# A change to a kernel

A Trainium2 kernel in raw Bass. Each change is traced through the code before it is run; then its result is given, and at the end why.

## The inputs

The reference program's inputs, by name, type and shape:

~~~text
L0_attn_x: float32 [2, 1024, 128]
L0_attn_Wq: float32 [128, 128]
L0_attn_Wk: float32 [128, 128]
L0_attn_Wv: float32 [128, 128]
L0_attn_Wo: float32 [128, 128]
L0_attn_lq1: float32 [4]
L0_attn_lk1: float32 [4]
L0_attn_lq2: float32 [4]
L0_attn_lk2: float32 [4]
L0_attn_rms_w: float32 [8]
L0_ffn_W_r: float32 [128, 128]
L0_ffn_W_k: float32 [128, 128]
L0_ffn_W_v: float32 [128, 128]
L0_ffn_mu_r: float32 [128]
L0_ffn_mu_k: float32 [128]
~~~

## The kernel

This version passes the check below. Parts that the changes do not touch are left out, as marked.

~~~python
import math
from contextlib import ExitStack
import concourse.bass as bass
from concourse import mybir
F32 = mybir.dt.float32
BF16 = mybir.dt.bfloat16
ALU = mybir.AluOpType
ACT = mybir.ActivationFunctionType
AX = mybir.AxisListType
P = 128
BANK = 512
HEADS = 16
D = P // HEADS // 2
VW = 2 * D
SUBS = 4
PAIR = 2
HALF = 256
STRIP = 32
VPAD = STRIP // 2
LAMBDA_INIT = 0.8 - 0.6 * math.exp(-0.3 * 12)
RMS_EPS = 1e-5
LN_EPS = 1e-5
NEG = -1e30
TERMS = [(0, 1), (0, 2), (0, 0), (1, 0), (2, 0), (1, 1)]
# ... lines 25 to 27 left out
MAX_UNITS = [
# ... lines 29 to 38 left out
NU = len(MAX_UNITS)
MSLOTS = 4
# ... lines 41 to 52 left out
FIRST_HALF = 3
# ... lines 54 to 56 left out
BLOCKS_OF = [(0, 3), (1, 2)]
def sum_pieces(k):
    pieces = []
    for c, kb, col, w in QUADS[k]:
        first = 4 - w // P
        for ab, own in enumerate(BLOCKS_OF):
            blocks = [q for q in own if q >= first]
            if blocks:
                cols = [col + P * (q - first) for q in blocks]
                pieces.append((c, kb, ab, 2 - len(blocks), cols))
# ... lines 67 to 75 stand in the diff
MAXIMA_SLOT = ex_slot(MAXIMA_AT, 1) + 1
RING = ex_slot(NQ - 1, 1) + 1
assert RING % EX_BANKS == 0
TILE_AT = {ex_slot(b, i): 2 * b + i for b in range(NQ) for i in range(2)}
def wait(eng, sem, value):
    if isinstance(value, int) and value <= 0:
        return
    eng.wait_ge(sem, value)
def build(nc, x, Wq, Wk, Wv, Wo, lq1, lk1, lq2, lk2, rms_w, W_r, W_k, W_v, mu_r, mu_k, out):
    B, S, _ = x.shape
    NB = S // P
    NT = B * NB
    NCH = NT * P // BANK
    GPB = 2 * HEADS // SUBS
    NG = B * GPB
    NSUB = NG * SUBS
    NPAIR = NSUB // PAIR
    SCALE = D ** -0.5
    q_rows = nc.dram_tensor("q_rows", (NSUB, STRIP, S), BF16, kind="Internal").ap()
    k_rows = nc.dram_tensor("k_rows", (NSUB, STRIP, S), BF16, kind="Internal").ap()
# ... lines 96 to 98 left out
    q_parts = q_rows.rearrange("s (g d) t -> s d g t", d=D)
    k_parts = k_rows.rearrange("s (g d) t -> s d g t", d=D)
    q_fill = nc.dram_tensor("q_fill", (STRIP - FILL, S), BF16, kind="Internal").ap()
    k_fill = nc.dram_tensor("k_fill", (STRIP - FILL, S), BF16, kind="Internal").ap()
    HEAD = 2 * SUBS * D
# ... lines 104 to 106 left out
    with ExitStack() as ctx:
        def sb(name, shape, dt=F32):
            return ctx.enter_context(nc.sbuf_tensor(name, shape, dt))
        def sem(name):
            return ctx.enter_context(nc.semaphore(name))
        x_tok = sb("x_tok", [P, NT, P])
        xT = sb("xT", [P, NT * P])
        wq_sb, wk_sb, wv_sb, wo_sb = (sb(n, [P, P]) for n in ("wq_sb", "wk_sb", "wv_sb", "wo_sb"))
# ... lines 115 to 120 stand in the diff
        mu1 = sb("mu1", [P, 2])
        rms_col = sb("rms_col", [P, 1])
        rms_scaled = sb("rms_scaled", [P, 1])
        lam_in = sb("lam_in", [P, 4, D])
        lam_prod = sb("lam_prod", [P, 2, D])
        lam_sum = sb("lam_sum", [P, 2])
        lam_exp = sb("lam_exp", [P, 2])
        lam_neg = sb("lam_neg", [P, 1])
        identf = sb("identf", [P, P])
# ... lines 130 to 137 left out
        parts = [[sb(f"part_{w}{a}", [P, B, S], BF16) for a in range(3)] for w in "qk"]
        rest = sb("rest", [P, 4, BANK])
        v_all = sb("v_all", [P, NG * NB * 2 * VW])
# ... lines 141 to 146 left out
        part_max = [sb(f"part_max{i}", [P, PAIR, NB * MSLOTS]) for i in range(2)]
        row_max = sb("row_max", [P, PAIR * NB])
        turn_max = sb("turn_max", [P, P // (PAIR * NB), PAIR * NB], BF16)
        max_rows = sb("max_rows", [2 * PAIR * NB, P], BF16)
# ... lines 151 to 154 left out
        lam_pair = sb("lam_pair", [P, NB * SUBS])
# ... lines 156 to 166 left out
        ex = ctx.enter_context(nc.psum_tensor("ex", [P, EX_BANKS, BANK], F32))
        acc = ctx.enter_context(nc.psum_tensor("acc", [P, BANK], F32))
        mx = [ctx.enter_context(nc.psum_tensor(f"mx{i}", [P, 2, BANK], F32)) for i in range(2)]
        wide = [mx[0][:, 0, :], mx[0][:, 1, :], mx[1][:, 0, :], mx[1][:, 1, :]]
        narrow = [ex[:, 0, :], ex[:, 1, :], ex[:, 2, :], acc[:]]
        main = [wide[0], wide[1], wide[2], wide[0]]
# ... lines 173 to 181 left out
        def attn_out(n, c, ab):
            first, last = BLOCKS_OF[ab]
# ... lines 184 to 186 left out
        names = """x_in0 x_in1 wqk_in wv_in w_in small_in bounce_in rms_in
                   ident fills_set fills_in mask_set vpad_set xcol_set
                   xt_done xt_copied_a xt_copied_d proj_done hi_done rest_done mid_done lo_done
                   v_done v_copied wt_done mu_ready wt_scaled lam_dots lam_exped lam_done rms_done
                   rows_head rows_b0 rows_b1 qkm_in0 qkm_in1 qke_in0 qke_in1 max_rows_in v_grp_set parts_set
# ... lines 192 to 200 stand in the diff
        s_qke = [s["qke_in0"], s["qke_in1"]]
        def pair_of_chunks(t):
            return t[:].rearrange("p b t -> p (b t)").bitcast(F32).rearrange("p (c t) -> p c t", c=2)
        attnT, k_relu, k_act = map(pair_of_chunks, parts[0])
        r_tanh, z0 = map(pair_of_chunks, parts[1][0:2])
        y = xT[:].rearrange("p (t c) -> p t c", t=NT)
        z = y
        res = v_all[:].rearrange("p (t c) -> p t c", t=NT)
# ... lines 209 to 215 left out
        x1T = sb("x1T", [P, B, 1 + S])
        st2 = sb("st2", [P, NT, 6])
        mv2 = sb("mv2", [P, NT, 2])
        ve2 = sb("ve2", [P, NT])
        rs2 = sb("rs2", [P, NT])
        nm2 = sb("nm2", [P, NT])
        shift2 = sb("shift2", [P, NT])
# ... lines 223 to 232 left out
        def place_maxima(sp, n, pr, visit):
            wait(sp, s_qke[pr], ROW_LOADS * (visit + 1))
            wait(sp, s["max_copied"], n + 1)
# ... lines 236 to 249 stand in the diff
            sp.dma_start(x_tok[:, NB:NT, :], x_tiles[:, NB:NT, :]).then_inc(s["x_in1"], 16)
            sp.dma_start(wo_sb[:], Wo).then_inc(s["w_in"], 16)
            for i, w in enumerate((W_r, W_k, W_v)):
                sp.dma_start(wf_sb[:, i, :], w).then_inc(s["w_in"], 16)
            def fill_rows(b, done):
                subs = slice(NSUB // B * b, NSUB // B * (b + 1))
# ... lines 256 to 261 left out
            for i, m in enumerate((mu_r, mu_k)):
                sp.dma_start(mu[:, i:i + 1], m.unsqueeze(1)).then_inc(s["small_in"], 16)
            for i, l in enumerate((lq1, lq2, lk1, lk2)):
                sp.dma_start(lam_in[:, i, :], l.partition_broadcast(P)).then_inc(s["small_in"], 16)
# ... lines 266 to 279 stand in the diff
            def pair(n, pr, g):
                if not isinstance(n, int) or n + 2 < NPAIR:
                    load_max_rows(sp, n + 2, pr)
                if not isinstance(n, int) or n + 1 < NPAIR:
# ... lines 284 to 291 left out
            sp.wait_ge(s["rows_b1"], 16 * (2 + 2 * len(TERMS)))
            with sp.Fori(1, NG // 2 - 1) as i:
                group(2 * i)
                group(2 * i + 1)
            group(NG - 2)
# ... lines 297 to 302 stand in the diff
        v_view = v_all[:].rearrange("p (n k h w) -> p n k h w", n=NG, k=NB, h=2)
        @block.gpsimd
        def _(pool):
            pool.memset(identf[:], 0.0).then_inc(s["ident"], 1)
# ... lines 307 to 360 left out
                pool.tensor_tensor(r_lam[:], r_den[par][:], lam_pair[:], ALU.mult).then_inc(s["norm_steps"], 1)
# ... lines 362 to 370 left out
                pool.tensor_tensor(attn_sq[:], attn[:], attn[:], ALU.mult).then_inc(s["norm_steps"], 1)
# ... lines 372 to 375 left out
                pool.tensor_tensor(sq2[:], sq4[:, :, 0:2], sq4[:, :, 2:4], ALU.add).then_inc(s["norm_steps"], 1)
                seen(6)
                pool.tensor_tensor(sq1[:], sq2[:, :, 0], sq2[:, :, 1], ALU.add).then_inc(s["norm_steps"], 1)
                seen(7)
                pool.tensor_tensor(sq_eps[:], sq1[:], eps_tile[:], ALU.add).then_inc(s["norm_steps"], 1)
            def place_attn(n):
                wait(pool, s["norm_steps"], 9 * n + 8)
                pool.tensor_tensor(r_rms[:], sq_eps[:], minus_half[:], ALU.pow).then_inc(s["norm_steps"], 1)
# ... lines 384 to 425 left out
            def root1(ch):
# ... lines 427 to 429 left out
                    root_and_shift(ch, ve1, rs1, nm1, shift1, s["stats1"], s["rooted1"], s["shifted1"])
            def root2(ch):
                if ch < NCH // B:
# ... lines 433 to 439 stand in the diff
                group(2 * i, 0)
# ... lines 441 to 447 stand in the diff
            def max_unit(g, pr, m):
                n = 2 * g + pr
                matmuls, masked, _ = MAX_UNITS[m]
                used = ROWS if masked else COARSE
                if m == 0:
                    wait(pe, s_qkm[pr], ROW_LOADS * (g + 1))
                wait(pe, s["maxed"], NU * n + m - 1)
                bank = mx_of(n, pr, m)
                for i, (col, qb, kb, nk) in enumerate(matmuls):
                    for jj in range(PAIR):
                        j = PAIR + jj
                        rows = slice(STRIP * j, STRIP * j + used)
                        last = pe.matmul(bank[:, jj, col:col + P * nk], qm[pr][rows, P * qb:P * (qb + 1)],
                                         km[pr][rows, P * kb:P * (kb + nk)], start=i == 0,
                                         stop=not masked and i == len(matmuls) - 1, skip_group_check=True)
                for c in range(4 if masked else 0):
                    for jj in range(PAIR):
                        j = PAIR + jj
                        rows = slice(STRIP * j, STRIP * (j + 1))
                        own = slice(STRIP * c, STRIP * (c + 1))
                        cols = mask[rows, c, own].unsqueeze(1).broadcast_to([STRIP, 4, STRIP])
                        last = pe.matmul(bank[:, jj, :].rearrange("p (a t) -> p a t", a=4)[:, :, own],
                                         pick[rows, c, :], cols, start=False, stop=c == 3,
                                         skip_group_check=True)
                last.then_inc(s["max_scored"], 1)
            def place_free(n, at):
                at -= EX_BANKS
                while True:
# ... lines 476 to 482 left out
                    if at == SUMS_SLOT and not (isinstance(n, int) and n == 0):
                        wait(pe, s["o_stored"], n)
                        return
                    if at == MAXIMA_SLOT and not (isinstance(n, int) and n == NPAIR - 1):
                        wait(pe, s["max_copied"], n + 2)
# ... lines 488 to 493 stand in the diff
            def score_burst(g, pr, b):
                n = 2 * g + pr
                if b == 0:
                    wait(pe, s_qke[pr], ROW_LOADS * (g + 1))
                    pe.wait_ge(s["max_rows_in"], 32 * n + 32)
# ... lines 499 to 509 left out
            def sum_burst(g, par, pr, k):
# ... lines 511 to 518 left out
                for c, kb, ab, i, cols in sum_pieces(k):
                    over = k == NQ - 1 or (alone and c == 0 and k == FIRST_HALF - 1)
                    bank = last_acc if alone and c == 1 else acc[:, 0:HALF]
                    shift = 0 if c == 1 else VPAD
                    first = k == 0 or (alone and c == 1 and k == FIRST_HALF - 1)
                    for jj in range(PAIR):
# ... lines 525 to 532 left out
                        last = pe.matmul(out, v, e, start=first, stop=over, skip_group_check=True)
                last.then_inc(s["summed"], 1)
            def turn_sums(count, pr, turned):
                pe.wait_ge(s["acc_copied"], count)
# ... lines 537 to 583 stand in the diff
                if ch == 0:
                    pe.wait_ge(s["maxed"], NU * NPAIR)
                if ch == 3:
                    pe.wait_ge(s["z_scaled"], 1)
                for i in range(4):
                    t = 4 * ch + i
                    last = pe.transpose(main[ch][:, P * i:P * (i + 1)], attn_tiles[:, t // NB, t % NB, :],
                                        identf[:])
                last.then_inc(s["a_turned"], 1)
            def project(ch):
                pe.wait_ge(s["rms_done"], 2)
                pe.wait_ge(s["a_copied"], ch + 1)
                for i in range(4):
                    last = pe.matmul(main[ch][:, P * i:P * (i + 1)], attnT[:, ch % 2, P * i:P * (i + 1)],
                                     wo_scaled[:], start=True, stop=True)
                last.then_inc(s["a_projected"], 1)
            def turn_x1(ch):
                pe.wait_ge(s["x1_ready"], ch + 1)
                for i in range(4):
                    last = pe.transpose(main[ch][:, P * i:P * (i + 1)], x1[:, 4 * ch + i, :], identf[:])
# ... lines 604 to 609 stand in the diff
                pe.matmul(main[ch], w_prev[:, 1, :], x1T[:, b, t0:t0 + BANK], start=False, stop=True)\
                    .then_inc(s["k_scored"], 1)
# ... lines 612 to 620 stand in the diff
            def ffn_o(ch):
                if side[ch] is main[ch]:
                    pe.wait_ge(s["r_gated"], ch + 1)
                pe.wait_ge(s["k_squared"], ch + 1)
                for i in range(4):
                    last = pe.matmul(main[ch][:, P * i:P * (i + 1)], k_act[:, ch % 2, P * i:P * (i + 1)], wvT[:],
# ... lines 627 to 633 stand in the diff
                static = isinstance(g, int)
                n = 2 * g + pr
                nxt, prev = (g + pr, 1 - pr), (g - 1 + pr, 1 - pr)
                for b in range(NQ):
                    m = b + EARLY
# ... lines 639 to 664 left out
                group(2 * i, 0)
                group(2 * i + 1, 1)
            group(NG - 2, 0)
# ... lines 668 to 733 stand in the diff
                nc.scalar.copy(o_rows[pr][:], acc[:, 0:HALF]).then_inc(s["acc_copied"], 1)
            def store_sums(g, par, pr, turned):
                act.wait_ge(s["acc_turned"], 2 * g + pr + 1)
                wait(act, s["norm_steps"], 9 * (g - 1))
# ... lines 738 to 751 left out
            def copy_attn(ch):
                act.wait_ge(s["a_turned"], ch + 1)
                nc.scalar.copy(attnT[:, ch % 2, :], main[ch]).then_inc(s["a_copied"], 1)
            def copy_x1(ch):
                b, t0 = ch * BANK // S, ch * BANK % S
                act.wait_ge(s["x1_turned"], ch + 1)
                nc.scalar.copy(x1T[:, b, 1 + t0:1 + t0 + BANK], main[ch]).then_inc(s["x1_copied"], 1)
            def relu_k(ch):
                act.wait_ge(s["k_scored"], ch + 1)
                nc.scalar.activation(k_relu[:, ch % 2, :], main[ch], ACT.Relu).then_inc(s["k_relued"], 1)
# ... lines 762 to 780 stand in the diff
                for b in range(NQ):
                    if not (static and n == 0):
                        act.wait_ge(s["summed"], NQ * (n - 1) + b + 1)
                    for i in range(PAIR):
# ... lines 785 to 798 left out
                    if static and g == NG - 1:
                        for stage, ch in beside.get((pr, b), []):
                            stage(ch)
# ... lines 802 to 808 stand in the diff
                group(2 * i, 0)
# ... lines 810 to 829 stand in the diff
                dve.wait_ge(s["xt_done"], ch + 1)
                nc.vector.tensor_copy(xT[:, BANK * ch:BANK * (ch + 1)], wide[ch]).then_inc(s["xt_copied_d"], 1)
            def remainder(m):
                dve.wait_ge(s["hi_done"], m + 1)
                wait(dve, s["lo_done"], m - 3)
                hi = parts[m % 2][0][:].rearrange("p b t -> p (b t)")[:, BANK * (m // 2):BANK * (m // 2 + 1)]
                nc.vector.scalar_tensor_tensor(out=rest[:, m % 4, :], in0=narrow[m % 4],
                                               scalar=SCALE if m % 2 == 0 else 1.0, in1=hi, op0=ALU.mult,
                                               op1=ALU.subtract).then_inc(s["rest_done"], 1)
            def low(m):
                dve.wait_ge(s["mid_done"], m + 1)
# ... lines 841 to 868 stand in the diff
                dve.wait_ge(s["max_scored"], NU * n + m + 1)
                if m == 0:
                    wait(dve, s["combined"], 2 * (n - 1))
                target = part_max[pr][:, :, at:at + step * (a - 1) + 1:step]
                nc.vector.tensor_reduce(target, mx_of(n, pr, m)[:].rearrange("p s (a b) -> p s a b", a=a),
                                        AX.X, ALU.max).then_inc(s["maxed"], 1)
            def combine(n, par):
                dve.wait_ge(s["maxed"], NU * (n + 1))
                nc.vector.tensor_reduce(row_max[:], part_max[par][:].rearrange("p j (q i) -> p (j q) i", i=MSLOTS),
                                        AX.X, ALU.max).then_inc(s["combined"], 1)
            def split_high(n):
                dve.wait_ge(s["combined"], 2 * n + 1)
                wait(dve, s["max_turned"], n)
                nc.vector.tensor_copy(turn_max[:, 0], row_max[:]).then_inc(s["combined"], 1)
            def split_low(n):
# ... lines 884 to 902 stand in the diff
            dve.wait_ge(s["rms_done"], 1)
            dve.wait_ge(s["w_in"], 16 * 4)
            nc.vector.tensor_scalar(wo_scaled[:], wo_sb[:], rms_scaled[:], None, ALU.mult).then_inc(s["rms_done"], 1)
# ... lines 906 to 910 left out
            def burst(g, par, pr, b):
                static = isinstance(g, int)
                n = 2 * g + pr
                m = b + EARLY
                if m < NU:
# ... lines 916 to 926 stand in the diff
            def group(g, par):
                for pr in range(PAIR):
# ... lines 929 to 931 left out
            group(1, 1)
            with dve.Fori(1, NG // 2 - 1) as i:
# ... lines 934 to 940 stand in the diff
                    nc.vector.bn_stats(st[:, 4 * ch + i, :], src[:, 4 * ch + i, :]).then_inc(stats, 1)
                dve.wait_ge(stats, 9 * ch + 4)
                for i in range(4):
                    nc.vector.bn_aggr(mv[:, 4 * ch + i, :], st[:, 4 * ch + i, :]).then_inc(stats, 1)
                dve.wait_ge(stats, 9 * ch + 8)
                tiles = slice(4 * ch, 4 * ch + 4)
# ... lines 947 to 969 stand in the diff
                    .then_inc(s["k_squared"], 1)
            def norm_ffn(ch):
                dve.wait_ge(s["o_scored"], ch + 1)
                dve.wait_ge(s["r_gated"], ch + 1)
                nc.vector.scalar_tensor_tensor(out=z0[:, ch % 2, :], in0=r_tanh[:, ch % 2, :], scalar=1.0,
                                               in1=main[ch], op0=ALU.add, op1=ALU.mult)\
                    .then_inc(s["z_scaled"], 1)
                dve.wait_ge(s["z_scaled"], ch + 1)
                nc.vector.tensor_tensor(z[:, 4 * ch:4 * ch + 4, :], z0[:, ch % 2, :].rearrange("p (t c) -> p t c", t=4),
                                        x1[:, 4 * ch:4 * ch + 4, :], ALU.add).then_inc(s["z_ready"], 1)
                dve.wait_ge(s["z_ready"], ch + 1)
                norm_stats(z, st2, mv2, ve2, nm2, ch, s["stats2"])
# ... lines 982 to 1006 left out
            def place_half(c):
                dve.wait_ge(s["half_rooted"], c + 1)
                for ab in range(2):
                    nc.vector.tensor_tensor(attn_out(NG - 1, c, ab), attn_chunks[:, c, ab], r_rms_chunks[:, c, ab],
                                            ALU.mult).then_inc(s["attn_ready"], 1)
            norm_attn(0)
# ... lines 1013 to 1034 stand in the diff
def kernel(**inputs):
    import numpy as _np
    import concourse.bacc as _bacc
# ... lines 1038 to 1040 left out
    arrays, args = {}, []
    for name in _INS:
        a = _np.ascontiguousarray(inputs[name])
        arrays[f"in_{name}"] = a
        args.append(nc.dram_tensor(f"in_{name}", a.shape, _mybir.dt.from_np(a.dtype), kind="ExternalInput").ap())
    shape = inputs["L0_attn_x"].shape
    args.append(nc.dram_tensor("out_0", shape, _mybir.dt.float32, kind="ExternalOutput").ap())
# ... lines 1048 to 1050 left out
~~~

## The check

Each version is built for the chip and then run in the instruction-level simulator with its race detector on. The run must end, and the outputs must be finite and agree with the reference within bounds. A version can fail by a data race, a semaphore race, a deadlock, NaN or inf, wrong values, a read of memory that it has not written, or a refusal by the build. The simulator fills memory that was never written with NaN and refuses most reads of bytes that still belong to an earlier tile.

## Change 1, to the kernel above

~~~diff
--- before.py
+++ after.py
@@ -67,9 +67,10 @@
     return pieces
 EARLY = 8
 assert EARLY < NU
-TAKE_AT, TURN_AT, MAXIMA_AT, INVERT_AT = 3, 6, 4, 1
+TAKE_AT, TURN_AT, MAXIMA_AT, INVERT_AT = 3, 7, 5, 2
 LAG = 4
 EX_BANKS = 3
+V_ORDER = (2, 3, 0, 1)
 def ex_slot(b, i):
     return 2 * b + i + 2 * (b > TURN_AT) + (b > MAXIMA_AT)
 SUMS_SLOT = ex_slot(TURN_AT, 1) + 1
@@ -115,6 +116,9 @@
         wf_sb = sb("wf_sb", [P, 3, P])
         wo_scaled = sb("wo_scaled", [P, P])
         w_cur = sb("w_cur", [P, 2, P])
+        w_both = sb("w_both", [P, 2, P])
+        x_step = sb("x_step", [P, BANK])
+        x_mixed = [sb(f"x_mixed{i}", [P, 2, BANK]) for i in range(2)]
         w_prev = sb("w_prev", [P, 2, P])
         wvT = sb("wvT", [P, P])
         mu = sb("mu", [P, 2])
@@ -192,9 +196,9 @@
                    max_scored maxed combined max_split max_turned max_copied
                    scored exped masked summed acc_copied acc_turned o_stored
                    normed_d attn_ready a_turned a_copied a_projected y_added stats1 x1_ready
-                   x1_turned x1_copied k_scored r_scored k_relued r_gated k_squared o_scored z_scaled z_ready
+                   x1_turned x1_copied x_stepped x_mixed k_scored r_scored k_relued r_gated k_squared o_scored z_scaled z_ready
                    stats2 rooted1 rooted2 half_set half_steps half_rooted shifted1 shifted2 quad_seen
-                   den_inverted values_seen norm_seen norm_steps lam_paired out_ready
+                   den_inverted values_seen norm_seen norm_steps lam_paired out_ready rest_ready
                    out_stored""".split()
         s = {n: sem(n) for n in names}
         s_qkm = [s["qkm_in0"], s["qkm_in1"]]
@@ -236,14 +240,15 @@
             for e in range(2):
                 sp.dma_start(qe[pr][FILL + e:PAIR * STRIP:STRIP, :].rearrange("j (q t) -> j q t", t=P),
                              max_rows[PAIR * NB * e:PAIR * NB * (e + 1), :]).then_inc(s["max_rows_in"], 16)
-        def write_parts(eng, which, b, own, done):
+        def write_part(eng, w, part, b, own, done):
             subs = slice((b * P + own.start) // D, (b * P + own.stop) // D)
-            for part, need in ((0, "hi_done"), (1, "mid_done"), (2, "lo_done")):
-                eng.wait_ge(s[need], 4 * (b + 1))
-                for w in which:
-                    for i in (i for i, term in enumerate(TERMS) if term[w] == part):
-                        eng.dma_start((q_parts, k_parts)[w][subs, :, i, :], parts[w][part][own, b, :])\
-                            .then_inc(done, 16)
+            eng.wait_ge(s[("hi_done", "mid_done", "lo_done")[part]], 4 * (b + 1))
+            for i in (i for i, term in enumerate(TERMS) if term[w] == part):
+                eng.dma_start((q_parts, k_parts)[w][subs, :, i, :], parts[w][part][own, b, :]).then_inc(done, 16)
+        def write_parts(eng, b, own, done):
+            for part in range(3):
+                for w in range(2):
+                    write_part(eng, w, part, b, own, done)
         @block.sync
         def _(sp):
             sp.dma_start(x_tok[:, 0:NB, :], x_tiles[:, 0:NB, :]).then_inc(s["x_in0"], 16)
@@ -266,14 +271,15 @@
             sp.dma_start(w_bounce, rms_w.partition_broadcast(HEADS)).then_inc(s["bounce_in"], 16)
             sp.wait_ge(s["fills_in"], 32)
             fill_rows(0, s["rows_head"])
-            write_parts(sp, (0,), 0, slice(0, HEAD), s["rows_head"])
+            for w, part in ((0, 0), (1, 0), (0, 1)):
+                write_part(sp, w, part, 0, slice(0, HEAD), s["rows_head"])
             sp.wait_ge(s["rows_head"], 16 * (2 + 2 * len(TERMS)))
             load_max_rows(sp, 0, 0)
             load_exp_rows(sp, 0, 0)
             load_max_rows(sp, 1, 1)
-            write_parts(sp, (0, 1), 0, slice(HEAD, P), s["rows_b0"])
+            write_parts(sp, 0, slice(HEAD, P), s["rows_b0"])
             fill_rows(1, s["rows_b1"])
-            write_parts(sp, (0, 1), 1, slice(0, P), s["rows_b1"])
+            write_parts(sp, 1, slice(0, P), s["rows_b1"])
             sp.wait_ge(s["bounce_in"], 16)
             sp.dma_start(rms_col[:], w_bounce.rearrange("h w -> (h w)").unsqueeze(1)).then_inc(s["rms_in"], 16)
             place_maxima(sp, 0, 0, 0)
@@ -297,6 +303,8 @@
             group(NG - 1)
             for c in range(NCH):
                 sp.wait_ge(s["out_ready"], c + 1)
+                if c == NCH - 1:
+                    sp.wait_ge(s["rest_ready"], 1)
                 sp.dma_start(out_tiles[:, 4 * c:4 * c + 4, :], res[:, 4 * c:4 * c + 4, :])\
                     .then_inc(s["out_stored"], 16)
             sp.wait_ge(s["out_stored"], 16 * NCH)
@@ -433,7 +441,7 @@
                     root(ch, ve2, rs2, s["stats2"], s["rooted2"])
                 else:
                     root_and_shift(ch, ve2, rs2, nm2, shift2, s["stats2"], s["rooted2"], s["shifted2"])
-            beside = {(0, 2): [(root1, 0)], (0, 8): [(root1, 1)], (1, 7): [(root2, 0)], (1, 8): [(root_half, 0)]}
+            beside = {(0, 2): [(root1, 0)], (0, 7): [(root1, 1)], (1, 7): [(root2, 0)], (1, 8): [(root_half, 0)]}
             group(0, 0)
             group(1, 1)
             with pool.Fori(1, NG // 2 - 1) as i:
@@ -441,7 +449,7 @@
                 group(2 * i + 1, 1)
             group(NG - 2, 0)
             group(NG - 1, 1)
-            for stage, arg in ((root2, 1), (root_half, 1), (root1, 2), (root1, 3), (root2, 2), (root2, 3)):
+            for stage, arg in ((root_half, 1), (root2, 1), (root1, 2), (root1, 3), (root2, 2), (root2, 3)):
                 stage(arg)
         @block.tensor
         def _(pe):
@@ -488,6 +496,8 @@
                         return
                     at -= EX_BANKS
             def turn_maxima(n, bank):
+                if isinstance(n, int) and n == 0:
+                    pe.wait_ge(s["v_copied"], 1)
                 pe.wait_ge(s["max_split"], n + 1)
                 pe.transpose(ex[:, bank, :].bitcast(BF16)[:, 0:P],
                              turn_max[:].rearrange("p e r -> p (e r)"), identb[:]).then_inc(s["max_turned"], 1)
@@ -537,47 +547,63 @@
                 for i in range(2):
                     last = pe.transpose(turned[:, P * i:P * (i + 1)], o_rows[pr][:, P * i:P * (i + 1)], identf[:])
                 last.then_inc(s["acc_turned"], 1)
+            def turn_x(ch):
+                for t in range(4 * ch, 4 * ch + 4):
+                    last = pe.transpose(wide[ch][:, P * (t % 4):P * (t % 4 + 1)], x_tok[:, t, :], identf[:])
+                last.then_inc(s["xt_done"], 1)
+            def project_qk(m):
+                ch = m // 2
+                wait(pe, s["rest_done"], m - 3)
+                pe.matmul(narrow[m % 4], (wq_sb, wk_sb)[m % 2][:], xT[:, BANK * ch:BANK * (ch + 1)], start=True,
+                          stop=True).then_inc(s["proj_done"], 1)
+            def project_v(ch, i):
+                if i == 0:
+                    pe.wait_ge(s["wv_in"], 16)
+                    pe.wait_ge(s["rest_done"], 2 * NCH)
+                t = 4 * ch + i
+                valued = pe.matmul(narrow[ch][:, P * i:P * (i + 1)], xT[:, P * t:P * (t + 1)], wv_sb[:], start=True,
+                                   stop=True)
+                if i == 3:
+                    valued.then_inc(s["v_done"], 1)
+            def turn_weights():
+                pe.wait_ge(s["w_in"], 16 * 4)
+                pe.wait_ge(s["v_copied"], 2)
+                for i in range(3):
+                    last = pe.transpose(acc[:, P * i:P * (i + 1)], wf_sb[:, i, :], identf[:])
+                last.then_inc(s["wt_done"], 1)
             pe.wait_ge(s["ident"], 5)
-            for b in range(B):
-                pe.wait_ge(s[f"x_in{b}"], 16)
-                for t in range(b * NB, (b + 1) * NB):
-                    last = pe.transpose(wide[t // 4][:, P * (t % 4):P * (t % 4 + 1)], x_tok[:, t, :], identf[:])
-                    if t % 4 == 3:
-                        last.then_inc(s["xt_done"], 1)
-                if b == 0:
-                    pe.wait_ge(s["wqk_in"], 32)
-                for ch in (2 * b, 2 * b + 1):
-                    pe.wait_ge(s["xt_copied_a" if ch % 2 == 0 else "xt_copied_d"], b + 1)
-                    for w, weights in enumerate((wq_sb, wk_sb)):
-                        m = 2 * ch + w
-                        wait(pe, s["rest_done"], m - 3)
-                        pe.matmul(narrow[m % 4], weights[:], xT[:, BANK * ch:BANK * (ch + 1)], start=True,
-                                  stop=True).then_inc(s["proj_done"], 1)
-            pe.wait_ge(s["wv_in"], 16)
-            pe.wait_ge(s["rest_done"], 2 * NCH)
-            for t in range(NT):
-                last = pe.matmul(narrow[t // 4][:, P * (t % 4):P * (t % 4 + 1)], xT[:, P * t:P * (t + 1)],
-                                 wv_sb[:], start=True, stop=True)
-                if t % 4 == 3:
-                    last.then_inc(s["v_done"], 1)
-            pe.wait_ge(s["w_in"], 16 * 4)
-            pe.wait_ge(s["v_copied"], 1)
-            for i in range(3):
-                last = pe.transpose(narrow[0][:, P * i:P * (i + 1)], wf_sb[:, i, :], identf[:])
-            last.then_inc(s["wt_done"], 1)
+            pe.wait_ge(s["x_in0"], 16)
+            turn_x(0)
+            turn_x(1)
+            pe.wait_ge(s["wqk_in"], 32)
+            pe.wait_ge(s["xt_copied_a"], 1)
+            project_qk(0)
+            project_qk(1)
+            pe.wait_ge(s["xt_copied_d"], 1)
+            project_qk(2)
+            project_qk(3)
+            pe.wait_ge(s["x_in1"], 16)
+            turn_x(2)
+            turn_x(3)
+            for ch in (2, 3):
+                pe.wait_ge(s["xt_copied_d"], ch)
+                project_qk(2 * ch)
+                project_qk(2 * ch + 1)
             pe.wait_ge(s["mask_set"], 2 * SUBS)
-            pe.wait_ge(s["xt_copied_a"], B)
-            pe.wait_ge(s["xt_copied_d"], B)
             pe.wait_ge(s["parts_set"], 3)
-            for m in range(NU):
-                max_unit(0, 0, m)
-            for m in range(3):
-                max_unit(0, 1, m)
+            values = {3 + i: [(V_ORDER[i // 4], i % 4)] for i in range(12)}
+            values[NU + EARLY - 2] = [(V_ORDER[3], 0), (V_ORDER[3], 1)]
+            values[NU + EARLY - 1] = [(V_ORDER[3], 2), (V_ORDER[3], 3)]
+            for u in range(NU + EARLY):
+                max_unit(0, u // NU, u % NU)
+                for ch, i in values.get(u, []):
+                    project_v(ch, i)
+                if u == NU + 3:
+                    turn_maxima(0, 2)
+                if u == NU + 4:
+                    turn_weights()
+            pe.wait_ge(s["wt_scaled"], 1)
             pe.wait_ge(s["v_copied"], NCH)
-            turn_maxima(0, 2)
-            for m in range(3, EARLY):
-                max_unit(0, 1, m)
-            pe.wait_ge(s["wt_scaled"], 1)
             attn_tiles = attn_n[:].rearrange("p (q b e) -> p b q e", q=NB, b=B)
             def turn_attn(ch):
                 pe.wait_ge(s["attn_ready"], (4 * GPB, 4 * GPB, 4 * NG - 2, 4 * NG)[ch])
@@ -604,6 +630,11 @@
                 last.then_inc(s["x1_turned"], 1)
             def ffn_k(ch):
                 b, t0 = ch * BANK // S, ch * BANK % S
+                if ch < 2:
+                    pe.wait_ge(s["x_mixed"], 2 * ch + 1)
+                    pe.matmul(main[ch], w_both[:, 1, :], x_mixed[ch][:, 1, :], start=True, stop=True)\
+                        .then_inc(s["k_scored"], 1)
+                    return
                 pe.wait_ge(s["xcol_set"], 1)
                 pe.wait_ge(s["x1_copied"], ch + 1)
                 pe.matmul(main[ch], w_cur[:, 1, :], x1T[:, b, 1 + t0:1 + t0 + BANK], start=True, stop=False)
@@ -612,9 +643,14 @@
             def ffn_r(ch):
                 b, t0 = ch * BANK // S, ch * BANK % S
                 pe.wait_ge(s["k_relued"], ch + 1 if side[ch] is main[ch] else ch)
+                if ch < 2:
+                    pe.wait_ge(s["x_mixed"], 2 * ch + 2)
                 for i in range(4):
                     o = side[ch][:, P * i:P * (i + 1)]
                     t1 = t0 + P * i
+                    if ch < 2:
+                        last = pe.matmul(o, x_mixed[ch][:, 0, P * i:P * (i + 1)], w_both[:, 0, :], start=True, stop=True)
+                        continue
                     pe.matmul(o, x1T[:, b, 1 + t1:1 + t1 + P], w_cur[:, 0, :], start=True, stop=False)
                     last = pe.matmul(o, x1T[:, b, t1:t1 + P], w_prev[:, 0, :], start=False, stop=True)
                 last.then_inc(s["r_scored"], 1)
@@ -627,7 +663,7 @@
                                      start=True, stop=True)
                 last.then_inc(s["o_scored"], 1)
             beside = {(0, 1): [(turn_attn, 0)], (0, 2): [(turn_attn, 1)], (0, 3): [(project, 0)],
-                      (0, 4): [(project, 1)], (0, 8): [(turn_x1, 0)], (1, 0): [(ffn_k, 0)], (1, 1): [(turn_x1, 1)],
+                      (0, 4): [(project, 1)], (0, 8): [(turn_x1, 0)], (1, 0): [(turn_x1, 1)], (1, 1): [(ffn_k, 0)],
                       (1, 2): [(ffn_r, 0)], (1, 3): [(ffn_k, 1)], (1, 4): [(ffn_o, 0)], (1, 5): [(ffn_r, 1)],
                       (1, 7): [(ffn_o, 1)]}
             def pair(g, par, pr):
@@ -668,66 +704,74 @@
             group(NG - 1, 1)
             sum_burst(NG - 1, 1, 1, NQ - 4)
             sum_burst(NG - 1, 1, 1, NQ - 3)
-            turn_attn(2)
             sum_burst(NG - 1, 1, 1, NQ - 2)
             sum_burst(NG - 1, 1, 1, NQ - 1)
             turn_sums(NPAIR + 1, 0, last_acc)
+            turn_attn(2)
             project(2)
             turn_attn(3)
             project(3)
-            for ch in (2, 3):
-                turn_x1(ch)
-                ffn_k(ch)
-                ffn_r(ch)
-                ffn_o(ch)
+            turn_x1(2)
+            ffn_k(2)
+            ffn_r(2)
+            turn_x1(3)
+            ffn_o(2)
+            ffn_k(3)
+            ffn_r(3)
+            ffn_o(3)
         @block.scalar
         def _(act):
             for weights, source in ((wq_sb, Wq), (wk_sb, Wk)):
                 act.dma_start(weights[:], source).then_inc(s["wqk_in"], 16)
             act.dma_start(wv_sb[:], Wv).then_inc(s["wv_in"], 16)
-            def copy_x(ch):
-                act.wait_ge(s["xt_done"], ch + 1)
-                nc.scalar.copy(xT[:, BANK * ch:BANK * (ch + 1)], wide[ch]).then_inc(s["xt_copied_a"], 1)
+            def copy_maxima(n, bank):
+                wait(act, s["max_rows_in"], 32 * n)
+                act.wait_ge(s["max_turned"], n + 1)
+                nc.scalar.copy(max_rows[:], ex[:, bank, :].bitcast(BF16)[0:2 * PAIR * NB, 0:P])\
+                    .then_inc(s["max_copied"], 1)
             def high(m):
                 act.wait_ge(s["proj_done"], m + 1)
                 hi = parts[m % 2][0][:].rearrange("p b t -> p (b t)")[:, BANK * (m // 2):BANK * (m // 2 + 1)]
-                nc.scalar.activation(hi,
-                                     narrow[m % 4], ACT.Copy, scale=SCALE if m % 2 == 0 else 1.0)\
+                nc.scalar.activation(hi, narrow[m % 4], ACT.Copy, scale=SCALE if m % 2 == 0 else 1.0)\
                     .then_inc(s["hi_done"], 1)
             def middle(m):
                 act.wait_ge(s["rest_done"], m + 1)
                 nc.scalar.copy(parts[m % 2][1][:].rearrange("p b t -> p (b t)")[:, BANK * (m // 2):BANK * (m // 2 + 1)],
                                rest[:, m % 4, :]).then_inc(s["mid_done"], 1)
+            def copy_values(i):
+                ch = V_ORDER[i]
+                b, kb = ch // 2, ch % 2 * 4
+                act.wait_ge(s["v_done"], i + 1)
+                src = narrow[ch].rearrange("p (k g w) -> p k g w", k=4, g=GPB)
+                dst = v_all[:].rearrange("p (b g k w) -> p b k g w", b=B, g=GPB, k=NB)[:, b, kb:kb + 4]
+                nc.scalar.copy(dst, src).then_inc(s["v_copied"], 1)
+            act.wait_ge(s["xt_done"], 1)
+            nc.scalar.copy(xT[:, 0:BANK], wide[0]).then_inc(s["xt_copied_a"], 1)
             for b in range(B):
-                copy_x(2 * b)
                 high(4 * b)
                 for m in range(4 * b + 1, 4 * b + 4):
                     high(m)
                     middle(m - 1)
                 middle(4 * b + 3)
                 if b == 0:
-                    write_parts(act, (1,), 0, slice(0, HEAD), s["rows_head"])
-            for ch in range(NCH):
-                b, kb = ch // 2, ch % 2 * 4
-                act.wait_ge(s["v_done"], ch + 1)
-                src = narrow[ch].rearrange("p (k g w) -> p k g w", k=4, g=GPB)
-                dst = v_all[:].rearrange("p (b g k w) -> p b k g w", b=B, g=GPB, k=NB)[:, b, kb:kb + 4]
-                nc.scalar.copy(dst, src).then_inc(s["v_copied"], 1)
+                    for w, part in ((1, 1), (1, 2), (0, 2)):
+                        write_part(act, w, part, 0, slice(0, HEAD), s["rows_head"])
             act.wait_ge(s["lam_dots"], 2)
             nc.scalar.activation(lam_exp[:], lam_sum[:], ACT.Exp).then_inc(s["lam_exped"], 1)
+            copy_values(0)
+            copy_values(1)
+            copy_maxima(0, 2)
             act.wait_ge(s["wt_done"], 1)
-            nc.scalar.activation(wvT[:], narrow[0][:, 2 * P:3 * P], ACT.Copy, scale=0.5)
+            nc.scalar.activation(wvT[:], acc[:, 2 * P:3 * P], ACT.Copy, scale=0.5)
             act.wait_ge(s["mu_ready"], 1)
             for i in range(2):
-                src = narrow[0][:, P * i:P * (i + 1)]
+                src = acc[:, P * i:P * (i + 1)]
                 nc.scalar.activation(w_cur[:, i, :], src, ACT.Copy, scale=mu[:, i:i + 1])
-                last = nc.scalar.activation(w_prev[:, i, :], src, ACT.Copy, scale=mu1[:, i:i + 1])
+                nc.scalar.activation(w_prev[:, i, :], src, ACT.Copy, scale=mu1[:, i:i + 1])
+                last = nc.scalar.copy(w_both[:, i, :], src)
             last.then_inc(s["wt_scaled"], 1)
-            def copy_maxima(n, bank):
-                wait(act, s["max_rows_in"], 32 * n)
-                act.wait_ge(s["max_turned"], n + 1)
-                nc.scalar.copy(max_rows[:], ex[:, bank, :].bitcast(BF16)[0:2 * PAIR * NB, 0:P])\
-                    .then_inc(s["max_copied"], 1)
+            copy_values(2)
+            copy_values(3)
             def take_sums(n, pr):
                 act.wait_ge(s["summed"], NQ * (n + 1))
                 wait(act, s["acc_turned"], n - 1)
@@ -762,19 +806,20 @@
             def gate_r(ch):
                 act.wait_ge(s["r_scored"], ch + 1)
                 nc.scalar.activation(r_tanh[:, ch % 2, :], side[ch], ACT.Tanh, scale=0.5).then_inc(s["r_gated"], 1)
-            def apply_norm(src, rs, shift, dst, ch, shifted, ready):
+            def apply_norm(src, rs, shift, dst, ch, shifted, ready, count=4):
                 act.wait_ge(shifted, ch - 1)
-                for i in range(4):
+                for i in range(count):
                     t = 4 * ch + i
                     last = nc.scalar.activation(dst[:, t, :], src[:, t, :], ACT.Identity, bias=shift[:, t:t + 1],
                                                 scale=rs[:, t:t + 1])
                 last.then_inc(ready, 1)
             def apply1(ch):
                 apply_norm(y, rs1, shift1, x1, ch, s["shifted1"], s["x1_ready"])
-            def apply2(ch):
-                apply_norm(z, rs2, shift2, res, ch, s["shifted2"], s["out_ready"])
-            beside = {(0, 1): [(copy_attn, 0)], (0, 2): [(copy_attn, 1)], (0, 8): [(copy_x1, 0)], (1, 1): [(relu_k, 0)],
-                      (1, 2): [(copy_x1, 1)], (1, 3): [(gate_r, 0)], (1, 4): [(relu_k, 1)], (1, 6): [(gate_r, 1)]}
+            def apply2(ch, count=4):
+                apply_norm(z, rs2, shift2, res, ch, s["shifted2"], s["out_ready"], count)
+            beside = {(0, 1): [(copy_attn, 0)], (0, 2): [(copy_attn, 1)], (0, 8): [(copy_x1, 0)],
+                      (1, 0): [(copy_x1, 1)], (1, 1): [(relu_k, 0)], (1, 2): [(gate_r, 0)], (1, 3): [(relu_k, 1)],
+                      (1, 5): [(gate_r, 1)]}
             def pair(g, par, pr):
                 static = isinstance(g, int)
                 n = 2 * g + pr
@@ -802,7 +847,6 @@
             def group(g, par):
                 pair(g, par, 0)
                 pair(g, par, 1)
-            copy_maxima(0, 2)
             group(0, 0)
             group(1, 1)
             with act.Fori(1, NG // 2 - 1) as i:
@@ -810,20 +854,20 @@
                 group(2 * i + 1, 1)
             group(NG - 2, 0)
             group(NG - 1, 1)
-            copy_attn(2)
             take_half(1)
             store_half(1)
+            copy_attn(2)
             copy_attn(3)
             apply1(2)
             copy_x1(2)
+            apply1(3)
             relu_k(2)
-            apply1(3)
             gate_r(2)
             copy_x1(3)
             relu_k(3)
             gate_r(3)
             apply2(2)
-            apply2(3)
+            apply2(3, 2)
         @block.vector
         def _(dve):
             def copy_x(ch):
@@ -841,28 +885,34 @@
                 cols = slice(BANK * (m // 2), BANK * (m // 2 + 1))
                 mid, lo = (parts[m % 2][a][:].rearrange("p b t -> p (b t)")[:, cols] for a in (1, 2))
                 nc.vector.tensor_tensor(lo, rest[:, m % 4, :], mid, ALU.subtract).then_inc(s["lo_done"], 1)
-            for b in range(B):
-                copy_x(2 * b + 1)
-                remainder(4 * b)
-                for m in range(4 * b + 1, 4 * b + 4):
-                    remainder(m)
-                    low(m - 1)
-                low(4 * b + 3)
-            dve.wait_ge(s["small_in"], 16 * 6)
-            nc.vector.tensor_tensor(lam_prod[:], lam_in[:, 0:2, :], lam_in[:, 2:4, :], ALU.mult)\
-                .then_inc(s["lam_dots"], 1)
-            dve.wait_ge(s["lam_dots"], 1)
-            nc.vector.tensor_reduce(lam_sum[:], lam_prod[:], AX.X, ALU.add).then_inc(s["lam_dots"], 1)
-            nc.vector.tensor_scalar(mu1[:], mu[:], -1.0, 1.0, ALU.mult, ALU.add).then_inc(s["mu_ready"], 1)
-            dve.wait_ge(s["lam_exped"], 1)
-            nc.vector.scalar_tensor_tensor(out=lam_neg[:], in0=lam_exp[:, 1:2], scalar=-LAMBDA_INIT,
-                                           in1=lam_exp[:, 0:1], op0=ALU.add, op1=ALU.subtract)\
-                .then_inc(s["lam_done"], 1)
-            dve.wait_ge(s["lam_done"], 1)
-            lam_view = lam_pair[:].rearrange("p (a s x) -> p s a x", s=2, x=4)
-            nc.vector.memset(lam_view[:, 0], 1.0).then_inc(s["lam_paired"], 1)
-            nc.vector.tensor_copy(lam_view[:, 1], lam_neg[:].unsqueeze(2).broadcast_to([P, NB * SUBS // 8, 4]))\
-                .then_inc(s["lam_paired"], 1)
+            def lambda_dots():
+                dve.wait_ge(s["small_in"], 16 * 6)
+                nc.vector.tensor_tensor(lam_prod[:], lam_in[:, 0:2, :], lam_in[:, 2:4, :], ALU.mult)\
+                    .then_inc(s["lam_dots"], 1)
+                dve.wait_ge(s["lam_dots"], 1)
+                nc.vector.tensor_reduce(lam_sum[:], lam_prod[:], AX.X, ALU.add).then_inc(s["lam_dots"], 1)
+                nc.vector.tensor_scalar(mu1[:], mu[:], -1.0, 1.0, ALU.mult, ALU.add).then_inc(s["mu_ready"], 1)
+            def lambda_pairs():
+                dve.wait_ge(s["lam_exped"], 1)
+                nc.vector.scalar_tensor_tensor(out=lam_neg[:], in0=lam_exp[:, 1:2], scalar=-LAMBDA_INIT,
+                                               in1=lam_exp[:, 0:1], op0=ALU.add, op1=ALU.subtract)\
+                    .then_inc(s["lam_done"], 1)
+                dve.wait_ge(s["lam_done"], 1)
+                lam_view = lam_pair[:].rearrange("p (a s x) -> p s a x", s=2, x=4)
+                nc.vector.memset(lam_view[:, 0], 1.0).then_inc(s["lam_paired"], 1)
+                nc.vector.tensor_copy(lam_view[:, 1], lam_neg[:].unsqueeze(2).broadcast_to([P, NB * SUBS // 8, 4]))\
+                    .then_inc(s["lam_paired"], 1)
+            for i in range(2):
+                nc.vector.memset(part_max[i][:], NEG).then_inc(s["parts_set"], 1)
+            nc.vector.memset(turn_max[:, 2:], 0.0).then_inc(s["parts_set"], 1)
+            copy_x(1)
+            remainder(0)
+            for m in range(1, 4):
+                remainder(m)
+                low(m - 1)
+            low(3)
+            copy_x(2)
+            copy_x(3)
             def max_unit(g, pr, m):
                 n = 2 * g + pr
                 _, _, (a, at, step) = MAX_UNITS[m]
@@ -884,19 +934,19 @@
                 dve.wait_ge(s["combined"], 2 * n + 2)
                 nc.vector.tensor_tensor(turn_max[:, 1], row_max[:], turn_max[:, 0], ALU.subtract)\
                     .then_inc(s["max_split"], 1)
-            for i in range(2):
-                nc.vector.memset(part_max[i][:], NEG).then_inc(s["parts_set"], 1)
-            nc.vector.memset(turn_max[:, 2:], 0.0).then_inc(s["parts_set"], 1)
+            remainder(4)
+            remainder(5)
+            low(4)
             dve.wait_ge(s["parts_set"], 3)
-            for m in range(NU):
-                max_unit(0, 0, m)
-            combine(0, 0)
-            max_unit(0, 1, 0)
-            split_high(0)
-            max_unit(0, 1, 1)
-            split_low(0)
-            for m in range(2, EARLY):
-                max_unit(0, 1, m)
+            late = {0: [(remainder, 6), (low, 5)], 1: [(remainder, 7), (low, 6)], 2: [(low, 7)],
+                    NU: [(combine, 0, 0)], NU + 1: [(split_high, 0)], NU + 2: [(split_low, 0)]}
+            for u in range(NU + EARLY):
+                max_unit(0, u // NU, u % NU)
+                for step, *args in late.get(u, []):
+                    step(*args)
+                if u == 4:
+                    lambda_dots()
+            lambda_pairs()
             dve.wait_ge(s["rms_in"], 16)
             nc.vector.tensor_scalar(rms_scaled[:], rms_col[:], (1.0 - LAMBDA_INIT) * VW ** 0.5, None, ALU.mult)\
                 .then_inc(s["rms_done"], 1)
@@ -916,11 +966,11 @@
                     max_unit(g + pr, 1 - pr, m)
                 elif not (static and n + 2 >= NPAIR):
                     max_unit(g + 1, pr, m - NU)
-                if m == NU - 1:
+                if m == NU:
                     combine(n + 1, 1 - pr)
-                if m == NU:
+                if m == NU + 1:
                     split_high(n + 1)
-                if m == NU + 1:
+                if m == NU + 2:
                     split_low(n + 1)
                 if (pr, b) == (1, INVERT_AT) and not (static and g == 0):
                     invert(g - 1, 1 - par)
@@ -934,7 +984,7 @@
                 group(2 * i, 0)
                 group(2 * i + 1, 1)
             group(NG - 2, 0)
-            for b in range(3):
+            for b in range(NU - EARLY + 3):
                 burst(NG - 1, 1, 0, b)
             def norm_stats(src, st, mv, ve, nm, ch, stats):
                 for i in range(4):
@@ -947,23 +997,34 @@
                 if ch >= NCH // B:
                     nc.vector.tensor_scalar(nm[:, tiles], mv[:, tiles, 0], -1.0, None, ALU.mult)
                 nc.vector.tensor_scalar(ve[:, tiles], mv[:, tiles, 1], LN_EPS, None, ALU.add).then_inc(stats, 1)
-            def apply_norm(src, mv, rs, dst, ch, rooted, ready):
+            def apply_norm(src, mv, rs, dst, ch, rooted, ready, first=0):
                 dve.wait_ge(rooted, ch + 1)
-                for i in range(4):
+                for i in range(first, 4):
                     t = 4 * ch + i
                     last = nc.vector.tensor_scalar(dst[:, t, :], src[:, t, :], mv[:, t, 0:1], rs[:, t:t + 1],
                                                    ALU.subtract, ALU.mult)
                 last.then_inc(ready, 1)
             def apply1(ch):
                 apply_norm(y, mv1, rs1, x1, ch, s["rooted1"], s["x1_ready"])
-            def apply2(ch):
-                apply_norm(z, mv2, rs2, res, ch, s["rooted2"], s["out_ready"])
+            def apply2(ch, first=0):
+                apply_norm(z, mv2, rs2, res, ch, s["rooted2"], s["rest_ready" if first else "out_ready"], first)
             def norm_attn(ch):
                 dve.wait_ge(s["a_projected"], ch + 1)
                 nc.vector.tensor_tensor(y[:, 4 * ch:4 * ch + 4, :], main[ch].rearrange("p (t c) -> p t c", t=4),
                                         x_tok[:, 4 * ch:4 * ch + 4, :], ALU.add).then_inc(s["y_added"], 1)
                 dve.wait_ge(s["y_added"], ch + 1)
                 norm_stats(y, st1, mv1, ve1, nm1, ch, s["stats1"])
+            def mix_x(ch):
+                b, t0 = ch * BANK // S, ch * BANK % S
+                dve.wait_ge(s["xcol_set"], 1)
+                dve.wait_ge(s["x1_copied"], ch + 1)
+                wait(dve, s["x_mixed"], 2 * ch)
+                now, past = x1T[:, b, 1 + t0:1 + t0 + BANK], x1T[:, b, t0:t0 + BANK]
+                nc.vector.tensor_tensor(x_step[:], now, past, ALU.subtract).then_inc(s["x_stepped"], 1)
+                dve.wait_ge(s["x_stepped"], ch + 1)
+                for i in (1, 0):
+                    nc.vector.scalar_tensor_tensor(out=x_mixed[ch][:, i, :], in0=x_step[:], scalar=mu[:, i:i + 1],
+                                                   in1=past, op0=ALU.mult, op1=ALU.add).then_inc(s["x_mixed"], 1)
             def square_k(ch):
                 dve.wait_ge(s["k_relued"], ch + 1)
                 nc.vector.tensor_tensor(k_act[:, ch % 2, :], k_relu[:, ch % 2, :], k_relu[:, ch % 2, :], ALU.mult)\
@@ -1013,22 +1074,25 @@
             norm_attn(1)
             apply1(0)
             apply1(1)
+            mix_x(0)
             invert(NG - 2, 0)
+            mix_x(1)
             square_k(0)
             norm_ffn(0)
             square_k(1)
+            norm_ffn(1)
             normalise_half(0)
-            norm_ffn(1)
-            place_half(0)
             apply2(0)
             normalise_half(1)
+            place_half(0)
+            place_half(1)
             norm_attn(2)
-            place_half(1)
             apply2(1)
             norm_attn(3)
             for ch in (2, 3):
                 square_k(ch)
                 norm_ffn(ch)
+            apply2(3, 2)
 _INS = ["L0_attn_x", "L0_attn_Wq", "L0_attn_Wk", "L0_attn_Wv", "L0_attn_Wo", "L0_attn_lq1", "L0_attn_lk1",
         "L0_attn_lq2", "L0_attn_lk2", "L0_attn_rms_w", "L0_ffn_W_r", "L0_ffn_W_k", "L0_ffn_W_v",
         "L0_ffn_mu_r", "L0_ffn_mu_k"]
~~~

### Trace

1. The diff in order.
   - Constants TAKE_AT/TURN_AT/MAXIMA_AT/INVERT_AT become 3/7/5/2, and V_ORDER is new.
   - SBUF gains w_both, x_step and two x_mixed; semaphores gain x_stepped, x_mixed and rest_ready.
   - write_parts splits into write_part, and the head DMAs are shared out differently.
   - The last output store also waits for rest_ready.
   - Pool moves root1(1) and swaps root_half(1) with root2(1).
   - The PE prologue interleaves values, maxima and weight turns.
   - ffn_k/ffn_r use x_mixed for chunks 0 and 1; the PE and ACT tails are reordered.
   - The ACT prologue is reordered and weight turns move to acc. The DVE prologue is interleaved, combine/split come one burst later, mix_x is added and the tail is reordered.

2. Shapes. Two batches and NCH = 4 give NT = 16, NB = 8, NG = 16, NPAIR = 32. The `beside` keys reach burst 8 and line numbers suggest nine units, so NQ = NU = 9 is taken.

3. Ring. `ex_slot(5,1)+1` = 12 (bank 0) for the maxima; `ex_slot(7,1)+1` = 17 (bank 2) for the sums; slot 18 is empty; burst 8 uses 19 and 20; RING = 21, divisible by 3. Does a score overwrite the maxima? Slot 15 (burst 7) steps back to 12 and meets `wait(pe, s["max_copied"], n + 2)`. Slot 20 steps back to 17 and meets the o_stored wait. Both dependent bursts still lie after MAXIMA_AT and TURN_AT. Slot 0 of the next pair passes over 18 and reaches 15; the wrap code itself is left out.

4. Head rows. TERMS gives 3, 2, 1 DMAs for parts 0, 1, 2 on either side. SP issues 3+3+2 = 8 and ACT 2+1+1 = 4, so 12 plus two fills meets `16 * (2 + 2 * len(TERMS))`. Each DMA waits for its part's count of 4.

5. xT. PE turns chunks 0 and 1; ACT copies 0, DVE copies 1, 2, 3, so xt_copied_d goes to 3. Projections of chunks 2 and 3 wait for 2 and 3. The removed waits protected the mx banks. By the first max_unit PE has seen xt_copied_a = 1 and xt_copied_d = 3, so all four readers of `wide` are done.

6. Can projection and DVE block each other? project_qk(7) needs rest_done 4, all from batch 0. DVE does remainder 4, 5 and low 4 before unit 0. remainder(6) and (7) follow units 0 and 1, needing hi_done 7 and 8, from projections PE finished before any unit. PE's project_v at u = 3 waits rest_done 8; DVE needs only units 0 and 1 scored for that. For `rest`, remainder(7) waits lo_done 4, and low waited for mid_done, so both readers are finished.

7. Values. u = 3..6 write chunk 2 (ex bank 2), 7..10 chunk 3 (acc), 11..14 chunk 0, 15 and 16 chunk 1. rest_done 8 implies hi_done 8, so the banks are free. turn_maxima at u = 12 waits v_copied 1, which is chunk 2, the bank it overwrites. turn_weights at u = 13 waits v_copied 2, which is chunk 3, the acc bank. The mapping is exact.

8. Does that prologue cycle? turn_maxima needs max_split 1, produced by DVE after unit 11, whose score PE issued earlier. ACT runs lam_exp (lam_dots 2 after unit 4), copies 0 and 1, copy_maxima, then wt_done from u = 13, then copies 2 and 3. Each needs only PE work already reachable. `wt_scaled` and v_copied NCH precede group 0, so acc and banks 0 and 1 are released. Pool's readers of v_all are left out; whether one assumes the old chunk order cannot be read here.

9. Maxima order. In pair n, DVE has the last unit of n+1 at b = 0, combine at 1, split_high at 2, split_low at 3; PE turns at b = 5. max_unit 0 of pair n+2 waits combined 2(n+1), met by split_high(n) beforehand; for n = 0 that is 2, reached at u = 10. row_max is rewritten only after a wait on later maxed increments from DVE itself, which follow split_low. The tail `range(NU - EARLY + 3)` is b = 0..3, covering split_low(31).

10. mix_x. Who writes its inputs? x1T by copy_x1(ch), covered by x1_copied ch+1; column zero by xcol_set; mu by small_in 96, already waited on by DVE. x_step is written, then waited through x_stepped; chunk 1 waits x_mixed 2 before rewriting it. past + mu*(now - past) equals mu*now + (1-mu)*past, matching w_cur and w_prev. Index 1 is made first: ffn_k waits 2ch+1 and reads index 1; ffn_r waits 2ch+2 and reads index 0. w_both is written before the wt_scaled increment. The operands are SBUF fp32; ffn_k(0) overwrites main[0] after x_mixed, hence after x1_copied.

11. Last group. PE (1,0) turns x1(1) and ACT (1,0) copies it. DVE does mix_x(0), invert(14), mix_x(1), square_k. invert needs sums turned at (0,7), earlier than PE's (1,3) wait for x_mixed 3. ACT relu 0, gate 0, relu 1, gate 1 at (1,1), (1,2), (1,3), (1,5) match PE k0, r0, k1, r1. norm_ffn(1) waits PE (1,7), and Pool reaches root_half(0) only at (1,8). Sums lag by LAG, so no return path shows.

12. Halves. normalise_half(1) needs store_half(1), which needs PE's last turn_sums. That turn now precedes turn_attn(2), which waits attn_ready 62 from place_half(0). This agrees with DVE's new order. A further question: normalise_half(1) now runs before DVE waits half_rooted 1, so might it overwrite what root_half(0) still reads? The printed operands `attn_chunks[:, c, ab]` and `r_rms_chunks[:, c, ab]` are indexed by half; the remaining scratch is in left-out lines. Pool's order, root_half(1) then root2(1), waits for inputs that DVE produces before it waits for either of these two roots.

13. Final chunks. turn_x1(3) writes wide[0] after x1_ready 4, which follows norm_attn(3)'s read; ACT does apply1(3) before relu_k(2), and PE has issued project(3), so no cycle. ffn_r(3) comes after ffn_k(3), which waits x1_copied 4, and ACT issues that copy after gate_r(2). The definition of `side` is left out, but this covers a shared bank.

14. Split store. ACT writes tiles 12 and 13 and raises out_ready to 4; DVE writes 14 and 15 after rooted2 4 and raises rest_ready. SP waits both for c = 3. Added SBUF is 8+2+1 = 11 KiB per partition, small against the Trainium skill's roughly 208 KiB usable.

15. Weighing. Every printed wait closes its access. The riskiest new accesses are the weight turns into acc, closed by `pe.wait_ge(s["v_copied"], 2)` under V_ORDER and by the later `wt_scaled` wait. The remaining doubt is the scratch of normalise_half and Pool's v_all reads, both unseen. The forecast is a pass.

Verdict before the run: it passes the check (chance of passing: 77 in 100).

### Result

The version passed the check. It also gave the right result on a Trainium2 chip.

## Why change 1 passed

A near version failed with a semaphore race:

~~~text
SemaphoreRace: DVE (I-5385) increments semaphore 188:out_ready from 3 to 4 and is not ordered after SP (I-323)'s wait for it >= 3, which can be met by Activation (I-4618) (incremented it to 3) and also by this update: on hardware the wait may pass after either.
~~~

From that version to this one:

~~~diff
--- before.py
+++ after.py
@@ -199,5 +199,5 @@
                    x1_turned x1_copied x_stepped x_mixed k_scored r_scored k_relued r_gated k_squared o_scored z_scaled z_ready
                    stats2 rooted1 rooted2 half_set half_steps half_rooted shifted1 shifted2 quad_seen
-                   den_inverted values_seen norm_seen norm_steps lam_paired out_ready
+                   den_inverted values_seen norm_seen norm_steps lam_paired out_ready rest_ready
                    out_stored""".split()
         s = {n: sem(n) for n in names}
@@ -303,5 +303,7 @@
             group(NG - 1)
             for c in range(NCH):
-                sp.wait_ge(s["out_ready"], c + 1 if c < NCH - 1 else NCH + 1)
+                sp.wait_ge(s["out_ready"], c + 1)
+                if c == NCH - 1:
+                    sp.wait_ge(s["rest_ready"], 1)
                 sp.dma_start(out_tiles[:, 4 * c:4 * c + 4, :], res[:, 4 * c:4 * c + 4, :])\
                     .then_inc(s["out_stored"], 16)
@@ -1006,5 +1008,5 @@
                 apply_norm(y, mv1, rs1, x1, ch, s["rooted1"], s["x1_ready"])
             def apply2(ch, first=0):
-                apply_norm(z, mv2, rs2, res, ch, s["rooted2"], s["out_ready"], first)
+                apply_norm(z, mv2, rs2, res, ch, s["rooted2"], s["rest_ready" if first else "out_ready"], first)
             def norm_attn(ch):
                 dve.wait_ge(s["a_projected"], ch + 1)
~~~

The easiest place to break was the last output chunk, now written by two engines. Activation runs `apply2(3, 2)` on tiles 12 and 13, and DVE runs its own `apply2(3, 2)` on tiles 14 and 15. SP stores a chunk after `sp.wait_ge(s["out_ready"], c + 1)`.

In this version DVE raises `out_ready` to 2, then Activation takes it to 3 and 4. Activation's chunk 2 waits for `shifted2`, which rests on statistics that DVE produces after its `apply2(1)`. DVE's last half goes to `s["rest_ready" if first else "out_ready"]`, so each value has one possible source. SP also waits for `rest_ready` when `c == NCH - 1`.

The near version let DVE increment `out_ready` there and made SP's last wait `NCH + 1`. The total was right. The message, however, says that SP's wait for 3 could be met by Activation's increment or by DVE's. If DVE's came first, chunk 2 could be stored before Activation had written it (not run on a chip). The deciding rule comes from the message: an update able to meet an earlier wait must be ordered after that wait, or after the increments that the wait counted.

In the prologue, `pe.wait_ge(s["v_copied"], 2)` guards the weight turns into `acc`, since `V_ORDER` makes chunk 3 the second copy.

The trace in hindsight. The forecast was right. Step 14 came nearest: it found that "SP waits both for c = 3" but did not ask which engine's increment could meet the wait for 3. Step 15 ranked the `acc` turns as riskiest; the near run points to the split store.

Step 8 is false in "Each needs only PE work already reachable": the same stretch of Activation code waits for `lam_dots` 2 and `mu_ready` 1, both raised by DVE in `lambda_dots()` after unit 4. The prologue still has no cycle.

Steps 2, 3, 8, 11, 12 and 13 lean partly on left-out lines. The pass settles, for the checker, the doubts over Pool's `v_all` readers, the `normalise_half` scratch and `side`.

To carry over. When one engine's work on a chunk is split between two engines, list for each value of the shared semaphore every increment that could meet an earlier wait. A correct final total does not order the second engine's increment after that wait, or after the increments that the wait counted.
